# A change to a kernel

A Trainium2 kernel in Tile for eight cores. Each change is traced through the code before it is run; then its result is given, and at the end why.

## The inputs

From the reference program:

~~~python
kernel_name = 'mk_decoder_postln_d1_seqx_r8_1b9ce9'
~~~

The reference program's inputs, by name, type and shape, before any split over the cores:

~~~text
x: bfloat16 [32, 64, 512]
ctx_4096: bfloat16 [32, 64, 512]
mask_BxSxS2_ff1: bfloat16 [32, 64, 64]
L0_attn_Wq: bfloat16 [512, 512]
L0_attn_bq: bfloat16 [512]
L0_attn_Wk: bfloat16 [512, 512]
L0_attn_bk: bfloat16 [512]
L0_attn_Wv: bfloat16 [512, 512]
L0_attn_bv: bfloat16 [512]
L0_attn_Wo: bfloat16 [512, 512]
L0_attn_bo: bfloat16 [512]
L0_xattn_wq: bfloat16 [512, 4096]
L0_xattn_wk: bfloat16 [512, 1024]
L0_xattn_wv: bfloat16 [512, 1024]
L0_xattn_wo: bfloat16 [4096, 512]
L0_ffn_gate_w: bfloat16 [16, 512]
L0_ffn_bias: bfloat16 [16]
L0_ffn_Wg: bfloat16 [16, 256, 512]
L0_ffn_Wu: bfloat16 [16, 256, 512]
L0_ffn_Wd: bfloat16 [16, 512, 256]
L0_ffn_Sg: bfloat16 [256, 512]
L0_ffn_Su: bfloat16 [256, 512]
L0_ffn_Sd: bfloat16 [512, 256]
~~~

## The kernel

This version passes the check below. Lines that stand in the diff are not repeated here, as marked.

~~~python
import math
import numpy as np
import ml_dtypes
import concourse.bass as bass
import concourse.tile as tile
from concourse import mybir
BF = mybir.dt.bfloat16
F32 = mybir.dt.float32
AF = mybir.ActivationFunctionType
ALU = mybir.AluOpType
AX = mybir.AxisListType
ALL = [list(range(8))]
CORES = ("core_a", "core_b", "hbm")
NEG = -1e30
EPS = 1e-5
def input_shard_spec():
    s = (CORES, None, None)
    return {
        "x": s,
        "ctx_4096": s,
        "mask_BxSxS2_ff1": s,
        "L0_ffn_Wg": s,
        "L0_ffn_Wu": s,
        "L0_ffn_Wd": s,
    }
def _tables():
    bf = ml_dtypes.bfloat16
    ident = np.eye(128, dtype=np.float32)
    q = np.arange(128)[:, None] % 64
    k = np.arange(64)[None, :]
    causal = np.where(k <= q, 0.0, NEG).astype(np.float32)
    inv = 1.0 / 10000.0 ** (np.arange(0, 128, 2, dtype=np.float32) / 128)
    ang = inv[:, None].astype(np.float32) * np.arange(64, dtype=np.float32)[None, :]
    cos = np.concatenate([np.cos(ang)] * 2, 0)
    sin = np.concatenate([np.sin(ang)] * 2, 0)
    cb = np.concatenate([ident, causal, cos, sin], 1).astype(bf)
    par = (np.arange(128) // 16) % 2
    cf = np.concatenate([ident, (par == 0)[:, None], (par == 1)[:, None]], 1).astype(np.float32)
    return cb, cf
def bc(ap, dim, n):
    ap = ap.unsqueeze(dim)
    sh = list(ap.shape)
    sh[dim] = n
    return ap.broadcast_to(sh)
def kernel(tc, ins, outs):
    nc = tc.nc
    ins = {k: v[tuple(slice(None) for _ in v.shape)] for k, v in ins.items()}
    outs = [o[tuple(slice(None) for _ in o.shape)] for o in outs]
    V, S, P, G = nc.vector, nc.scalar, nc.tensor, nc.gpsimd
    cbn, cfn = _tables()
# ... lines 51 to 56 stand in the diff
        tc.sbuf_pool(name="act", bufs=1) as act,
# ... lines 58 to 71 stand in the diff
        cosT = cb[:, 192:256]
        sinT = cb[:, 256:320]
        nat = {}
# ... lines 75 to 84 stand in the diff
        nc.scalar.dma_start(out=bqk[0:4, :], in_=ins["L0_attn_bq"].rearrange("(o p) -> o p", p=128))
# ... lines 86 to 95 stand in the diff
        nc.sync.dma_start(out=wv[:], in_=ins["L0_xattn_wv"].rearrange("(c p) n -> p c n", p=128))
        mk = act.tile([128, 2, 64], BF, name="mk")
# ... lines 98 to 128 stand in the diff
                pt = ps("ptr", BF)
                v = pt[:, 0:ncol * n * 128].rearrange("p (c r) -> p c r", c=ncol)
# ... lines 131 to 153 stand in the diff
            mv = wkp.tile([128, 2], F32, tag="mv", name="mv")
            V.bn_aggr(mv[:], st[:])
            ve = wkp.tile([128, 1], F32, tag="ve", name="ve")
            V.tensor_scalar(ve[:], mv[:, 1:2], EPS, None, ALU.add)
# ... lines 158 to 263 stand in the diff
            S.copy(ra[:], Aps.rearrange("p (n h k) -> p n h k", n=n, h=2))
            S.copy(rb[:], Bps.rearrange("p (n h k) -> p n h k", n=n, h=2))
            t1 = wkp.tile([128, 8, 64], BF, tag="t1", name="t1", bufs=1)
            t2 = wkp.tile([128, 8, 64], BF, tag="t2", name="t2", bufs=1)
            t3 = wkp.tile([128, 8, 64], BF, tag="t3", name="t3", bufs=1)
            t4 = wkp.tile([128, 8, 64], BF, tag="t4", name="t4", bufs=1)
            av = ra[:].rearrange("p n h k -> p (n h) k")
            bv = rb[:].rearrange("p n h k -> p (n h) k")
# ... lines 272 to 440 stand in the diff
            V.tensor_scalar(sg[:], th[:], 0.5, 0.5, ALU.mult, ALU.add)
            V.tensor_tensor(sg[:], sg[:], ebf[:], ALU.add)
            m8 = wkp.tile([128, 8], F32, tag="m8", name="m8")
            V.max(m8[:], sg[:])
            s4 = wkp.tile([128, 1], F32, tag="s4", name="s4")
            V.reduce_sum(s4[:], m8[:, 0:4], axis=AX.X)
            V.tensor_scalar(s4[:], s4[:], 1e-20, None, ALU.add)
            r4 = wkp.tile([128, 1], F32, tag="r4", name="r4")
            V.reciprocal(r4[:], s4[:])
# ... lines 450 to 472 stand in the diff
                    o = mat * 256 + i * 128
                    for c in range(4):
                        P.matmul(gu[:, o:o + 128], ww[:, c, i * 128:(i + 1) * 128], x2T[:, t, c, :],
                                 start=(c == 0), stop=(c == 3))
# ... lines 477 to 496 stand in the diff
            yb = wkp.tile([128, 512], BF, tag="xb", name="yb")
            V.tensor_scalar(yb[:], xp[:], mv[:, 0:1], rs[:], ALU.subtract, ALU.mult)
            every = big.tile([128, 8, 512], BF, offset=(96 + 8 * t) * KB, name=f"every{t}")
            with tc.collective(replica_groups=ALL, shared_outs=[every[:]], sems=1) as cc:
# ... lines 501 to 503 stand in the diff
~~~

## The check

Each version is built for the chip and then run in the instruction-level simulator with its race detector on. The run must end, and the outputs must be finite and agree with the reference within bounds. A version can fail by a data race, a semaphore race, a deadlock, NaN or inf, wrong values, a read of memory that it has not written, or a refusal by the build. The simulator fills memory that was never written with NaN and refuses most reads of bytes that still belong to an earlier tile. Tile gives a tile its slot at its first write; tiles of one tag take their slots in the order in which the code first writes them, while other ready work may be reordered; a deadlock over slots is found when the kernel is built. The race detector takes semaphore waits and drains, with what follows from them, as order. Queue order serves between TensorE's matmuls and transposes, except in the row-tile case below; on another engine it does not order a compute instruction's write after an earlier compute instruction's read, whatever the distance. It also counts as data races, when nothing orders them, two engines on one PSUM bank and 32-partition quadrant, reads included; two matmuls from different row tiles of one tiling mode into one bank and quadrant; and two Pool instructions in which different Q7 cores both read or both write the same 16 partitions, the cores being counted from each operand's start partition. A wait on an engine's compute instruction covers its earlier compute instructions. Most reads of SBUF or PSUM bytes last written under another tensor's name are refused, padding included.

## Change 1, to the kernel above

~~~diff
--- before.py
+++ after.py
@@ -51,6 +51,7 @@
     cb_d = nc.inline_tensor(cbn, "const_bf")
     cf_d = nc.inline_tensor(cfn, "const_f32")
     KB = 1024
+    ET = mybir.EngineType
     with (
         tc.sbuf_pool(name="big", bufs=1) as big,
         tc.sbuf_pool(name="cst", bufs=1) as cst,
@@ -58,14 +59,15 @@
         tc.sbuf_pool(name="wk", bufs=2) as wkp,
         tc.psum_pool(name="ps", bufs=6) as psp,
         tc.psum_pool(name="acc", bufs=2) as accp,
+        tc.manual_schedule(engines={ET.PE, ET.DVE, ET.Activation, ET.Pool, ET.SP}),
     ):
         def ps(name="b", dt=F32):
             return psp.tile([128, 512] if dt == F32 else [128, 1024], dt, tag="ps", name=name)
+        xf = ins["x"].flatten_outer_dims()
+        cxf = ins["ctx_4096"].flatten_outer_dims()
         cb = cst.tile([128, 320], BF, name="cb")
         nc.sync.dma_start(out=cb[:], in_=cb_d[:, :])
         xn = big.tile([128, 2, 512], BF, offset=80 * KB, name="xn")
-        xf = ins["x"].flatten_outer_dims()
-        cxf = ins["ctx_4096"].flatten_outer_dims()
         nc.scalar.dma_start(out=xn[:], in_=xf.rearrange("(t p) d -> p t d", p=128))
         ident = cb[:, 0:128]
         causal = cb[:, 128:192]
@@ -75,10 +77,11 @@
         wT = {}
         for i, nm in enumerate(("q", "k", "v", "o")):
             wT[nm] = big.tile([128, 4, 512], BF, offset=i * 4 * KB, name="wT_" + nm)
-        for i, nm in enumerate(("q", "k", "v", "o")):
-            nt = big.tile([128, 4, 512], BF, offset=(16 + 4 * (i % 2)) * KB, name="nat_" + nm)
-            nc.sync.dma_start(out=nt[:], in_=ins["L0_attn_W" + nm].rearrange("(o p) d -> p o d", p=128))
-            nat[nm] = nt
+            nat[nm] = big.tile([128, 4, 512], BF, offset=(16, 20, 40, 44)[i] * KB, name="nat_" + nm)
+        def load_nat(nm):
+            nc.sync.dma_start(out=nat[nm][:], in_=ins["L0_attn_W" + nm].rearrange("(o p) d -> p o d", p=128))
+        load_nat("q")
+        load_nat("k")
         cf = cst.tile([128, 130], F32, name="cf")
         nc.scalar.dma_start(out=cf[:], in_=cf_d[:, :])
         bqk = cst.tile([8, 128], BF, name="bqk")
@@ -86,10 +89,12 @@
         nc.scalar.dma_start(out=bqk[4:8, :], in_=ins["L0_attn_bk"].rearrange("(o p) -> o p", p=128))
         bvb = cst.tile([128, 512], BF, name="bvb")
         nc.scalar.dma_start(out=bvb[:], in_=ins["L0_attn_bv"].partition_broadcast(128))
-        bob = cst.tile([128, 512], BF, name="bob")
+        bob = cst.tile([128, 512], BF, tag="bob", name="bob")
         nc.scalar.dma_start(out=bob[:], in_=ins["L0_attn_bo"].partition_broadcast(128))
+        load_nat("v")
+        load_nat("o")
         cx = big.tile([128, 2, 512], BF, offset=82 * KB, name="cx")
-        nc.scalar.dma_start(out=cx[:], in_=cxf.rearrange("(t p) d -> p t d", p=128))
+        nc.sync.dma_start(out=cx[:], in_=cxf.rearrange("(t p) d -> p t d", p=128))
         wk = big.tile([128, 4, 1024], BF, offset=24 * KB, name="wk")
         nc.sync.dma_start(out=wk[:], in_=ins["L0_xattn_wk"].rearrange("(c p) n -> p c n", p=128))
         wv = big.tile([128, 4, 1024], BF, offset=32 * KB, name="wv")
@@ -98,31 +103,32 @@
         nc.scalar.dma_start(
             out=mk[:], in_=ins["mask_BxSxS2_ff1"].flatten_outer_dims().rearrange("(t p) k -> p t k", p=128)
         )
-        gw = cst.tile([16, 512], BF, name="gw")
-        nc.scalar.dma_start(out=gw[:], in_=ins["L0_ffn_gate_w"][:, :])
         ebb = cst.tile([128, 16], BF, name="ebb")
         nc.scalar.dma_start(out=ebb[:], in_=ins["L0_ffn_bias"].partition_broadcast(128))
         wq = []
+        wqd = ins["L0_xattn_wq"].rearrange("(c p) n -> p c n", p=128)
         for g, off in enumerate((48, 56, 64, 72)):
-            w = big.tile([128, 4, 1024], BF, offset=off * KB, name=f"wq{g}")
-            wq.append(w)
-        wqd = ins["L0_xattn_wq"].rearrange("(c p) n -> p c n", p=128)
+            wq.append(big.tile([128, 4, 1024], BF, offset=off * KB, name=f"wq{g}"))
         def load_wq(g):
             nc.sync.dma_start(out=wq[g][:], in_=wqd[:, :, g * 1024:(g + 1) * 1024])
-        load_wq(0)
-        load_wq(1)
-        wo = big.tile([128, 32, 512], BF, offset=96 * KB, name="wo")
+        wod = ins["L0_xattn_wo"].rearrange("(h p) d -> p h d", p=128)
+        wos = [big.tile([128, 16, 512], BF, offset=96 * KB, name="wo0"), None]
+        def load_wo(i):
+            if i:
+                wos[1] = big.tile([128, 16, 512], BF, offset=112 * KB, name="wo1")
+            nc.sync.dma_start(out=wos[i][:], in_=wod[:, i * 16:(i + 1) * 16, :])
         myT = big.tile([128, 2, 3, 1024], BF, offset=134 * KB, name="myT")
         moe = [None, None]
         shw = big.tile([128, 3, 1024], BF, offset=128 * KB, name="shw")
+        def cpv(out, in_):
+            V.tensor_copy(out, in_)
+        def cps(out, in_):
+            S.copy(out, in_)
         evn = [0]
-        def evac(out, in_):
+        def alt(out, in_):
             evn[0] += 1
-            if evn[0] % 2:
-                V.tensor_copy(out, in_)
-            else:
-                S.copy(out, in_)
-        def transT(dst, src, nrow, ncol):
+            (cpv if evn[0] % 2 else cps)(out, in_)
+        def transT(dst, src, nrow, ncol, ev):
             per = 1024 // (ncol * 128)
             for r0 in range(0, nrow, per):
                 n = min(per, nrow - r0)
@@ -131,23 +137,15 @@
                 for c in range(ncol):
                     for r in range(n):
                         P.transpose(v[:, c, r * 128:(r + 1) * 128], src[:, r0 + r, c * 128:(c + 1) * 128], ident)
-                evac(dst[:, :, r0 * 128:(r0 + n) * 128], v)
+                ev(dst[:, :, r0 * 128:(r0 + n) * 128], v)
         xT = big.tile([128, 4, 256], BF, offset=84 * KB, name="xT")
-        transT(xT, xn, 2, 4)
-        pb = ps("pb", BF)
-        P.transpose(pb[:, 0:8], bqk[:, :], cb[0:8, 0:8])
+        xres = act.tile([128, 2, 512], F32, name="xres")
+        x1 = xres
+        x2 = xres
+        x1T = act.tile([128, 2, 4, 128], BF, name="x1T")
+        x2T = x1T
+        mh = cst.tile([128, 1], F32, name="mh")
         bcol = cst.tile([128, 8], F32, name="bcol")
-        V.tensor_copy(bcol[:], pb[:, 0:8])
-        for nm in ("q", "k", "v"):
-            transT(wT[nm], nat[nm], 4, 4)
-        xres = act.tile([128, 2, 512], F32, name="xres")
-        for t in range(2):
-            G.tensor_tensor(xres[:, t, :], xn[:, t, :], bob[:], ALU.add)
-        mh = cst.tile([128, 1], F32, name="mh")
-        G.memset(mh[:], -0.5)
-        x1 = xres
-        x1T = act.tile([128, 2, 4, 128], BF, name="x1T")
-        x2 = xres
         def ln_stats(src):
             st = wkp.tile([128, 6], F32, tag="st", name="st")
             V.bn_stats(st[:], src)
@@ -158,106 +156,124 @@
             rs = wkp.tile([128, 1], F32, tag="rs", name="rs")
             G.tensor_tensor(rs[:], ve[:], mh[:], ALU.pow)
             return mv, rs
-        def self_attn(t):
-            tok = slice(t * 128, (t + 1) * 128)
-            qps, kps, vps = ps("qps"), ps("kps"), ps("vps")
+        SA = [dict(), dict()]
+        so = lambda t, off: int((112 + 7.5 * t + off) * KB)
+        def s_q(t):
+            d = SA[t]
+            qps = ps("qps")
             for o in range(4):
                 for c in range(4):
-                    P.matmul(qps[:, o * 128:(o + 1) * 128], wT["q"][:, c, o * 128:(o + 1) * 128], xT[:, c, tok],
-                             start=(c == 0), stop=(c == 3))
-            qT = big.tile([128, 4, 128], BF, offset=int((96 + 12 * t + 0) * KB), name=f"qT{t}")
-            V.tensor_tensor(qT[:], qps[:].rearrange("p (o k) -> p o k", o=4),
-                            bc(bcol[:, 0:4], 2, 128), ALU.add)
+                    P.matmul(qps[:, o * 128:(o + 1) * 128], wT["q"][:, c, o * 128:(o + 1) * 128],
+                             xT[:, c, t * 128:(t + 1) * 128], start=(c == 0), stop=(c == 3))
+            d["qT"] = qT = big.tile([128, 4, 128], BF, offset=so(t, 0), name=f"qT{t}")
+            V.tensor_tensor(qT[:], qps[:].rearrange("p (o k) -> p o k", o=4), bc(bcol[:, 0:4], 2, 128), ALU.add)
+        def s_k(t):
+            d = SA[t]
+            kps = ps("kps")
             for o in range(4):
                 for c in range(4):
-                    P.matmul(kps[:, o * 128:(o + 1) * 128], wT["k"][:, c, o * 128:(o + 1) * 128], xT[:, c, tok],
-                             start=(c == 0), stop=(c == 3))
-            kT = big.tile([128, 4, 2, 64], BF, offset=int((96 + 12 * t + 1) * KB), name=f"kT{t}")
+                    P.matmul(kps[:, o * 128:(o + 1) * 128], wT["k"][:, c, o * 128:(o + 1) * 128],
+                             xT[:, c, t * 128:(t + 1) * 128], start=(c == 0), stop=(c == 3))
+            kT = big.tile([128, 4, 2, 64], BF, offset=so(t, 1), name=f"kT{t}")
             V.tensor_tensor(kT[:], kps[:].rearrange("p (o h k) -> p o h k", o=4, h=2),
                             bc(bc(bcol[:, 4:8], 2, 2), 3, 64), ALU.add)
-            kEO = big.tile([128, 4, 2, 2, 64], BF, offset=int((96 + 12 * t + 2) * KB), name=f"kEO{t}")
+            d["kEO"] = kEO = big.tile([128, 4, 2, 2, 64], BF, offset=so(t, 2), name=f"kEO{t}")
             for pr in range(2):
                 V.tensor_scalar(kEO[:, :, :, pr, :], kT[:], cf[:, 128 + pr:129 + pr], None, ALU.mult)
-            for c in range(4):
-                P.matmul(vps[:], xT[:, c, tok], wT["v"][:, c, :], start=(c == 0), stop=(c == 3))
-            Va = big.tile([128, 32, 17], BF, offset=int((96 + 12 * t + 4) * KB), name=f"Va{t}")
-            Vs = big.tile([128, 32, 17], BF, offset=int((96 + 12 * t + 5.5) * KB), name=f"Vs{t}")
+        def s_v(t):
+            d = SA[t]
+            vps = ps("vps")
+            for c in range(4):
+                P.matmul(vps[:], xT[:, c, t * 128:(t + 1) * 128], wT["v"][:, c, :], start=(c == 0), stop=(c == 3))
+            Va = d["Va"] = big.tile([128, 32, 17], BF, offset=so(t, 4), name=f"Va{t}")
+            Vs = d["Vs"] = big.tile([128, 32, 17], BF, offset=so(t, 5.25), name=f"Vs{t}")
             G.memset(Va[:, :, 16:17], 1.0)
             G.memset(Vs[:, :, 16:17], 1.0)
             V.tensor_tensor(Va[:, :, 0:16], vps[:].rearrange("p (h d) -> p h d", d=16),
                             bvb[:].rearrange("p (h d) -> p h d", d=16), ALU.add)
             S.copy(Vs[0:64, :, 0:16], Va[64:128, :, 0:16])
             S.copy(Vs[64:128, :, 0:16], Va[0:64, :, 0:16])
-            sc = []
-            for m in range(4):
-                s = ps("sc")
-                P.matmul(s[:].rearrange("p (h k) -> p h k", k=64), ident,
-                         bc(causal, 1, 8), start=True, stop=False, skip_group_check=True)
-                sc.append(s)
+        def s_sc(t, mm):
+            d = SA[t]
+            if mm == 0:
+                d["Pm"] = big.tile([128, 4, 8, 64], BF, offset=(40 + 4 * t) * KB, name=f"Pm{t}")
+                d["mx"] = wkp.tile([128, 4, 8], F32, tag="mx", name="mx")
+            qT, kEO, Pm, mx = d["qT"], d["kEO"], d["Pm"], d["mx"]
+            sc = {}
+            for m in (2 * mm, 2 * mm + 1):
+                sc[m] = ps("sc")
+                P.matmul(sc[m][:].rearrange("p (h k) -> p h k", k=64), ident, bc(causal, 1, 8),
+                         start=True, stop=False, skip_group_check=True)
             for c in range(4):
                 for hb in range(2):
-                    for m in range(4):
+                    for m in sc:
                         P.matmul(sc[m][hb * 64:(hb + 1) * 64, c * 128:(c + 1) * 128],
                                  qT[32 * m:32 * m + 32, c, hb * 64:(hb + 1) * 64],
                                  kEO[32 * m:32 * m + 32, c, hb, :, :].rearrange("p a k -> p (a k)"),
                                  start=False, stop=True, skip_group_check=True)
-            Pm = big.tile([128, 4, 8, 64], BF, offset=(40 + 4 * t) * KB, name=f"Pm{t}")
-            mx = wkp.tile([128, 4, 8], F32, tag="mx", name="mx")
-            for m in range(4):
+            for m in sc:
                 v = sc[m][:].rearrange("p (h k) -> p h k", k=64)
                 V.reduce_max(mx[:, m, :], v, axis=AX.X)
                 V.tensor_tensor(Pm[:, m], v, bc(mx[:, m, :], 2, 64), ALU.subtract)
                 S.activation(Pm[:, m], Pm[:, m], AF.Exp, scale=0.25)
-            PT = big.tile([128, 4, 4, 128], BF, offset=(88 + 4 * t) * KB, name=f"PT{t}")
-            for mm in range(2):
-                pt = ps("pt", BF)
-                for i in range(8):
-                    m, c = mm * 2 + i // 4, i % 4
-                    P.transpose(pt[:, i * 128:(i + 1) * 128],
-                                Pm[:, m, 2 * c:2 * c + 2, :].rearrange("p a k -> p (a k)"), ident)
-                evac(PT[:, 2 * mm:2 * mm + 2], pt[:].rearrange("p (m c k) -> p m c k", m=2, c=4))
-            att = big.tile([128, 512], BF, offset=int((96 + 12 * t + 7) * KB), name=f"att{t}")
-            ov = [ps("o0"), ps("o1")]
-            for m in range(4):
+        def s_tr(t, mm, ev):
+            d = SA[t]
+            if mm == 0:
+                d["PT"] = big.tile([128, 4, 4, 128], BF, offset=(88 + 4 * t) * KB, name=f"PT{t}")
+            Pm, PT = d["Pm"], d["PT"]
+            pt = ps("pt", BF)
+            for i in range(8):
+                m, c = mm * 2 + i // 4, i % 4
+                P.transpose(pt[:, i * 128:(i + 1) * 128],
+                            Pm[:, m, 2 * c:2 * c + 2, :].rearrange("p a k -> p (a k)"), ident)
+            ev(PT[:, 2 * mm:2 * mm + 2], pt[:].rearrange("p (m c k) -> p m c k", m=2, c=4))
+        def s_pv(t, mm):
+            d = SA[t]
+            if mm == 0:
+                d["ov"] = [ps("o0"), ps("o1")]
+            ov, PT = d["ov"], d["PT"]
+            for m in (2 * mm, 2 * mm + 1):
                 for c in range(4):
                     for hb in range(2):
                         for pr in range(2):
-                            vx = Va if pr == hb else Vs
+                            vx = d["Va"] if pr == hb else d["Vs"]
                             i = m * 4 + c
                             P.matmul(ov[pr][hb * 64:(hb + 1) * 64, i * 17:(i + 1) * 17],
                                      PT[pr * 64:(pr + 1) * 64, m, c, hb * 64:(hb + 1) * 64],
                                      vx[pr * 64:(pr + 1) * 64, c * 8 + m * 2 + pr, :],
                                      start=True, stop=True)
+            if mm == 0:
+                return
+            att = d["att"] = big.tile([128, 512], BF, offset=so(t, 0), name=f"att{t}")
             for pr in range(2):
                 o = ov[pr][:, 0:272].rearrange("p (m c d) -> p m c d", m=4, c=4)
                 rs = wkp.tile([128, 4, 4], F32, tag="rsm", name="rsm")
                 V.reciprocal(rs[:], o[:, :, :, 16])
                 V.tensor_tensor(att[:].rearrange("p (c m a d) -> p a m c d", c=4, m=4, a=2)[:, pr],
                                 o[:, :, :, 0:16], bc(rs[:], 3, 16), ALU.mult)
-            aT = big.tile([128, 4, 128], BF, offset=int((96 + 12 * t + 8) * KB), name=f"aT{t}")
+        def s_at(t):
+            d = SA[t]
+            aT = d["aT"] = big.tile([128, 4, 128], BF, offset=so(t, 1), name=f"aT{t}")
             pt = ps("pat", BF)
             for c in range(4):
-                P.transpose(pt[:, c * 128:(c + 1) * 128], att[:, c * 128:(c + 1) * 128], ident)
+                P.transpose(pt[:, c * 128:(c + 1) * 128], d["att"][:, c * 128:(c + 1) * 128], ident)
             S.copy(aT[:], pt[:, 0:512].rearrange("p (c k) -> p c k", c=4))
+        def s_wo(t):
+            d = SA[t]
             op = ps("op")
             for c in range(4):
-                P.matmul(op[:], aT[:, c, :], wT["o"][:, c, :], start=(c == 0), stop=(c == 3))
+                P.matmul(op[:], d["aT"][:, c, :], wT["o"][:, c, :], start=(c == 0), stop=(c == 3))
             xp = wkp.tile([128, 512], F32, tag="xp", name="xp")
             V.tensor_tensor(xp[:], op[:], xres[:, t, :], ALU.add)
             mv, rs = ln_stats(xp[:])
-            xb = wkp.tile([128, 512], BF, tag="xb", name="xb")
+            d["xb"] = xb = wkp.tile([128, 512], BF, tag="xb", name="xb")
             V.tensor_scalar(xb[:], xp[:], mv[:, 0:1], rs[:], ALU.subtract, ALU.mult)
-            G.tensor_scalar(x1[:, t, :], xp[:], mv[:, 0:1], rs[:], ALU.subtract, ALU.mult)
+            V.tensor_scalar(x1[:, t, :], xp[:], mv[:, 0:1], rs[:], ALU.subtract, ALU.mult)
+        def s_x1(t):
             pt = ps("pxt", BF)
             for c in range(4):
-                P.transpose(pt[:, c * 128:(c + 1) * 128], xb[:, c * 128:(c + 1) * 128], ident)
+                P.transpose(pt[:, c * 128:(c + 1) * 128], SA[t]["xb"][:, c * 128:(c + 1) * 128], ident)
             S.copy(x1T[:, t], pt[:, 0:512].rearrange("p (c k) -> p c k", c=4))
-        transT(wT["o"], nat["o"], 4, 4)
-        self_attn(0)
-        self_attn(1)
-        load_wq(2)
-        load_wq(3)
-        nc.sync.dma_start(out=wo[:], in_=ins["L0_xattn_wo"].rearrange("(h p) d -> p h d", p=128))
         def rope(Aps, Bps, n, dA, dB):
             ra = wkp.tile([128, 4, 2, 64], BF, tag="ra", name="ra")
             rb = wkp.tile([128, 4, 2, 64], BF, tag="rb", name="rb")
@@ -272,169 +288,172 @@
             cv = bc(cosT, 1, 8)
             sv = bc(sinT, 1, 8)
             V.tensor_tensor(t1[:], av, cv, ALU.mult)
+            V.tensor_tensor(t4[:], av, sv, ALU.mult)
             V.tensor_tensor(t2[:], bv, sv, ALU.mult)
+            V.tensor_tensor(t3[:], bv, cv, ALU.mult)
             V.tensor_tensor(dA, t1[:].rearrange("p a k -> p (a k)"), t2[:].rearrange("p a k -> p (a k)"), ALU.subtract)
-            V.tensor_tensor(t3[:], bv, cv, ALU.mult)
-            V.tensor_tensor(t4[:], av, sv, ALU.mult)
             V.tensor_tensor(dB, t3[:].rearrange("p a k -> p (a k)"), t4[:].rearrange("p a k -> p (a k)"), ALU.add)
         cT = big.tile([128, 4, 256], BF, offset=86 * KB, name="cT")
-        transT(cT, cx, 2, 4)
         kA = act.tile([128, 2, 4, 128], BF, name="kA")
         kB = act.tile([128, 2, 4, 128], BF, name="kB")
         VAs = [big.tile([128, 1024], BF, offset=(146 + 4 * t) * KB, name=f"VA{t}") for t in range(2)]
         VSs = [big.tile([128, 1024], BF, offset=(148 + 4 * t) * KB, name=f"VS{t}") for t in range(2)]
         mb = act.tile([128, 2, 64], BF, name="mb")
-        V.tensor_scalar(mb[:], mk[:], 0.0, NEG, ALU.is_equal, ALU.mult)
-        def cross_kv(t):
+        def c_k(t):
             tok = slice(t * 128, (t + 1) * 128)
             A, B = ps("ka"), ps("kb")
-            for g in range(4):
-                for half, dst in ((0, A), (1, B)):
+            for half, dst in ((0, A), (1, B)):
+                for g in range(4):
                     for c in range(4):
                         for i in range(2):
                             o = g * 256 + i * 128 + half * 64
                             P.matmul(dst[i * 64:(i + 1) * 64, g * 128:(g + 1) * 128], wk[:, c, o:o + 64],
                                      cT[:, c, tok], start=(c == 0), stop=(c == 3))
             rope(A[:], B[:], 4, kA[:, t].rearrange("p g k -> p (g k)"), kB[:, t].rearrange("p g k -> p (g k)"))
-            for nh in range(2):
-                vp = ps("vp")
-                for c in range(4):
-                    P.matmul(vp[:], cT[:, c, tok], wv[:, c, nh * 512:(nh + 1) * 512], start=(c == 0), stop=(c == 3))
-                S.copy(VAs[t][:, nh * 512:(nh + 1) * 512], vp[:])
-                S.copy(VSs[t][0:64, nh * 512:(nh + 1) * 512], vp[64:128, :])
-                V.tensor_copy(VSs[t][64:128, nh * 512:(nh + 1) * 512], vp[0:64, :])
-        cross_kv(0)
-        cross_kv(1)
+        def c_v(t, nh):
+            tok = slice(t * 128, (t + 1) * 128)
+            vp = ps("vp")
+            for c in range(4):
+                P.matmul(vp[:], cT[:, c, tok], wv[:, c, nh * 512:(nh + 1) * 512], start=(c == 0), stop=(c == 3))
+            S.copy(VAs[t][:, nh * 512:(nh + 1) * 512], vp[:])
+            S.copy(VSs[t][0:64, nh * 512:(nh + 1) * 512], vp[64:128, :])
+            S.copy(VSs[t][64:128, nh * 512:(nh + 1) * 512], vp[0:64, :])
         mn = [0]
         def mnat(shape):
             mn[0] += 1
             return big.tile(shape, BF, offset=(16 + 2 * (mn[0] % 4)) * KB, name=f"mnat{mn[0]}")
-        def trans_moe(j):
-            for i, nm in enumerate(("Wg", "Wu")):
-                nt = mnat([128, 2, 512])
-                nc.sync.dma_start(out=nt[:], in_=ins["L0_ffn_" + nm][j].rearrange("(r p) d -> p r d", p=128))
-                transT(myT[:, j, i].rearrange("p (c r) -> p c r", c=4), nt, 2, 4)
-            nt = mnat([128, 4, 256])
-            nc.sync.dma_start(out=nt[:], in_=ins["L0_ffn_Wd"][j].rearrange("(r p) d -> p r d", p=128))
-            transT(myT[:, j, 2].rearrange("p (c r) -> p c r", c=2), nt, 4, 2)
+        pend = []
+        def load_moe(srcs):
+            for dst, src, fl in srcs:
+                nt = mnat([128, 2, 512] if fl == 4 else [128, 4, 256])
+                nc.sync.dma_start(out=nt[:], in_=src.rearrange("(r p) d -> p r d", p=128))
+                pend.append((dst, nt, fl))
+        def trans_pend(n, ev):
+            for _ in range(n):
+                dst, nt, fl = pend.pop(0)
+                transT(dst.rearrange("p (c r) -> p c r", c=fl), nt, 2 if fl == 4 else 4, fl, ev)
         def bcast(j):
             moe[j] = big.tile([128, 8, 3, 1024], BF, offset=48 * j * KB, name=f"moe{j}")
             with tc.collective(replica_groups=ALL, shared_outs=[moe[j][:]], sems=1) as cc:
                 src = myT[:, j].rearrange("p a b -> p (a b)")
                 dst = moe[j][:].rearrange("p r a b -> p r (a b)")
-                inc = cc.remote_dma_broadcast_einops(dst, src, remote_sem=cc.sems[0], repeat="R p f -> S p R f")
+                cc.remote_dma_broadcast_einops(dst, src, remote_sem=cc.sems[0], repeat="R p f -> S p R f")
                 cc.wait_inc(cc.sems[0], 16, acquire=[moe[j][:]])
-        trans_moe(0)
-        trans_moe(1)
-        for i, nm in enumerate(("Sg", "Su")):
-            nt = mnat([128, 2, 512])
-            nc.sync.dma_start(out=nt[:], in_=ins["L0_ffn_" + nm].rearrange("(r p) d -> p r d", p=128))
-            transT(shw[:, i].rearrange("p (c r) -> p c r", c=4), nt, 2, 4)
-        nt = mnat([128, 4, 256])
-        nc.sync.dma_start(out=nt[:], in_=ins["L0_ffn_Sd"].rearrange("(r p) d -> p r d", p=128))
-        transT(shw[:, 2].rearrange("p (c r) -> p c r", c=2), nt, 4, 2)
-        bcast(0)
         gwT = cst.tile([128, 4, 16], F32, name="gwT")
-        pg = ps("pg", BF)
-        for c in range(4):
-            P.transpose(pg[:, c * 16:(c + 1) * 16], gw[:, c * 128:(c + 1) * 128], cb[0:16, 0:16])
-        V.tensor_copy(gwT[:], pg[:, 0:64].rearrange("p (c e) -> p c e", c=4))
         ebf = cst.tile([128, 16], F32, name="ebf")
-        V.tensor_copy(ebf[:], ebb[:])
-        x2T = x1T
         cwbs = [None, None]
-        def cross(t):
-            wop = accp.tile([128, 512], F32, tag="acc", name="wop")
-            for gp in range(2):
-                qA, qB = [], []
-                for g2 in range(2):
-                    g = gp * 2 + g2
-                    A, B = ps("qa"), ps("qb")
+        wops = [None, None]
+        U = {}
+        def x_q(t, gp):
+            d = U[t, gp] = dict(qA=[], qB=[])
+            for g2 in range(2):
+                g = gp * 2 + g2
+                A, B = ps("qa"), ps("qb")
+                for half, dst in ((0, A), (1, B)):
                     for j in range(4):
-                        for half, dst in ((0, A), (1, B)):
-                            for c in range(4):
-                                for i in range(2):
-                                    o = i * 512 + j * 128 + half * 64
-                                    P.matmul(dst[i * 64:(i + 1) * 64, j * 128:(j + 1) * 128],
-                                             wq[g][:, c, o:o + 64], x1T[:, t, c, :],
-                                             start=(c == 0), stop=(c == 3))
-                    a = wkp.tile([128, 4, 128], BF, tag=f"qA{g2}", name="qA", bufs=1)
-                    b = wkp.tile([128, 4, 128], BF, tag=f"qB{g2}", name="qB", bufs=1)
-                    rope(A[:], B[:], 4, a[:].rearrange("p g k -> p (g k)"), b[:].rearrange("p g k -> p (g k)"))
-                    qA.append(a)
-                    qB.append(b)
-                sc = []
+                        for c in range(4):
+                            for i in range(2):
+                                o = i * 512 + j * 128 + half * 64
+                                P.matmul(dst[i * 64:(i + 1) * 64, j * 128:(j + 1) * 128],
+                                         wq[g][:, c, o:o + 64], x1T[:, t, c, :], start=(c == 0), stop=(c == 3))
+                a = wkp.tile([128, 4, 128], BF, tag=f"qA{g2}", name="qA")
+                b = wkp.tile([128, 4, 128], BF, tag=f"qB{g2}", name="qB")
+                rope(A[:], B[:], 4, a[:].rearrange("p g k -> p (g k)"), b[:].rearrange("p g k -> p (g k)"))
+                d["qA"].append(a)
+                d["qB"].append(b)
+        def x_sc(t, gp):
+            d = U[t, gp]
+            sc = []
+            for rr in range(2):
+                s = ps("xsc")
+                P.matmul(s[:].rearrange("p (h k) -> p h k", k=64), ident, bc(mb[:, t], 1, 8),
+                         start=True, stop=False, skip_group_check=True)
+                sc.append(s)
+            for g2 in range(2):
+                g = gp * 2 + g2
+                for j in range(4):
+                    for half in range(2):
+                        qq, kk = (d["qA"], kA) if half == 0 else (d["qB"], kB)
+                        for hb in range(2):
+                            for rr in range(2):
+                                i = g2 * 4 + j
+                                P.matmul(sc[rr][hb * 64:(hb + 1) * 64, i * 64:(i + 1) * 64],
+                                         qq[g2][rr * 64:(rr + 1) * 64, j, hb * 64:(hb + 1) * 64],
+                                         kk[rr * 64:(rr + 1) * 64, t, g, hb * 64:(hb + 1) * 64],
+                                         start=False, stop=(half == 1), skip_group_check=True)
+            d["Pm"] = Pm = wkp.tile([128, 2, 8, 64], BF, tag="xPm", name="xPm")
+            mx = wkp.tile([128, 2, 8], F32, tag="xmx", name="xmx")
+            sm = wkp.tile([128, 2, 8], F32, tag="xsm", name="xsm")
+            rc = wkp.tile([128, 2, 8], F32, tag="xrc", name="xrc")
+            for rr in range(2):
+                v = sc[rr][:].rearrange("p (h k) -> p h k", k=64)
+                V.reduce_max(mx[:, rr, :], v, axis=AX.X)
+                V.tensor_tensor(Pm[:, rr], v, bc(mx[:, rr, :], 2, 64), ALU.subtract)
+                S.activation(Pm[:, rr], Pm[:, rr], AF.Exp, scale=1.0 / math.sqrt(128.0))
+            for rr in range(2):
+                V.reduce_sum(sm[:, rr, :], Pm[:, rr], axis=AX.X)
+                V.reciprocal(rc[:, rr, :], sm[:, rr, :])
+                G.tensor_tensor(Pm[:, rr], Pm[:, rr], bc(rc[:, rr, :], 2, 64), ALU.mult)
+        def x_tr(t, gp):
+            d = U[t, gp]
+            d["PT"] = PT = wkp.tile([128, 2, 4, 128], BF, tag="xPT", name="xPT")
+            pt = ps("xpt", BF)
+            for rr in range(2):
+                for i in range(4):
+                    P.transpose(pt[:, (rr * 4 + i) * 128:(rr * 4 + i + 1) * 128],
+                                d["Pm"][:, rr, 2 * i:2 * i + 2, :].rearrange("p a k -> p (a k)"), ident)
+            for rr in range(2):
+                (cpv if rr else cps)(PT[:, rr], pt[:, rr * 512:(rr + 1) * 512].rearrange("p (i k) -> p i k", i=4))
+        def x_pv(t, gp):
+            d = U[t, gp]
+            PT = d["PT"]
+            d["oT"] = []
+            for g2 in range(2):
+                g = gp * 2 + g2
+                oT = wkp.tile([128, 2, 2, 2, 128], BF, tag="oT", name="oT")
+                ov = [ps("xo0"), ps("xo1")]
                 for rr in range(2):
-                    s = ps("xsc")
-                    P.matmul(s[:].rearrange("p (h k) -> p h k", k=64), ident, bc(mb[:, t], 1, 8),
-                             start=True, stop=False, skip_group_check=True)
-                    sc.append(s)
-                for g2 in range(2):
-                    g = gp * 2 + g2
-                    for j in range(4):
-                        for half in range(2):
-                            qq, kk = (qA, kA) if half == 0 else (qB, kB)
-                            for hb in range(2):
-                                for rr in range(2):
-                                    i = g2 * 4 + j
-                                    P.matmul(sc[rr][hb * 64:(hb + 1) * 64, i * 64:(i + 1) * 64],
-                                             qq[g2][rr * 64:(rr + 1) * 64, j, hb * 64:(hb + 1) * 64],
-                                             kk[rr * 64:(rr + 1) * 64, t, g, hb * 64:(hb + 1) * 64],
-                                             start=False, stop=(half == 1), skip_group_check=True)
-                Pm = wkp.tile([128, 2, 8, 64], BF, tag="xPm", name="xPm")
-                mx = wkp.tile([128, 2, 8], F32, tag="xmx", name="xmx")
-                sm = wkp.tile([128, 2, 8], F32, tag="xsm", name="xsm")
-                rc = wkp.tile([128, 2, 8], F32, tag="xrc", name="xrc")
+                    kv = 2 * g + rr
+                    for hb in range(2):
+                        for jp in range(2):
+                            vx = VAs[t] if jp == hb else VSs[t]
+                            o = ov[jp][:].rearrange("p (r j h k) -> p r j h k", r=2, j=2, h=2)
+                            P.matmul(o[:, rr, :, hb, :],
+                                     vx[jp * 64:(jp + 1) * 64, kv * 128:(kv + 1) * 128],
+                                     PT[jp * 64:(jp + 1) * 64, rr, g2 * 2:g2 * 2 + 2, hb * 64:(hb + 1) * 64],
+                                     start=True, stop=True)
+                for jp in range(2):
+                    (cpv if jp else cps)(oT[:, :, :, jp, :], ov[jp][:].rearrange("p (r j k) -> p r j k", r=2, j=2))
+                d["oT"].append(oT)
+        def x_wo(t, gp):
+            d = U[t, gp]
+            if gp == 0:
+                wops[t] = accp.tile([128, 512], F32, tag="acc", name="wop")
+            for g2 in range(2):
+                g = gp * 2 + g2
                 for rr in range(2):
-                    v = sc[rr][:].rearrange("p (h k) -> p h k", k=64)
-                    V.reduce_max(mx[:, rr, :], v, axis=AX.X)
-                    V.tensor_tensor(Pm[:, rr], v, bc(mx[:, rr, :], 2, 64), ALU.subtract)
-                    S.activation(Pm[:, rr], Pm[:, rr], AF.Exp, scale=1.0 / math.sqrt(128.0))
-                    V.reduce_sum(sm[:, rr, :], Pm[:, rr], axis=AX.X)
-                    V.reciprocal(rc[:, rr, :], sm[:, rr, :])
-                    G.tensor_tensor(Pm[:, rr], Pm[:, rr], bc(rc[:, rr, :], 2, 64), ALU.mult)
-                PT = wkp.tile([128, 2, 4, 128], BF, tag="xPT", name="xPT")
-                pt = ps("xpt", BF)
-                for rr in range(2):
-                    for i in range(4):
-                        P.transpose(pt[:, (rr * 4 + i) * 128:(rr * 4 + i + 1) * 128],
-                                    Pm[:, rr, 2 * i:2 * i + 2, :].rearrange("p a k -> p (a k)"), ident)
-                evac(PT[:], pt[:].rearrange("p (r i k) -> p r i k", r=2, i=4))
-                for g2 in range(2):
-                    g = gp * 2 + g2
-                    oT = wkp.tile([128, 2, 2, 2, 128], BF, tag="oT", name="oT")
-                    ov = [ps("xo0"), ps("xo1")]
-                    for rr in range(2):
-                        kv = 2 * g + rr
-                        for hb in range(2):
-                            for jp in range(2):
-                                vx = VAs[t] if jp == hb else VSs[t]
-                                o = ov[jp][:].rearrange("p (r j h k) -> p r j h k", r=2, j=2, h=2)
-                                P.matmul(o[:, rr, :, hb, :],
-                                         vx[jp * 64:(jp + 1) * 64, kv * 128:(kv + 1) * 128],
-                                         PT[jp * 64:(jp + 1) * 64, rr, g2 * 2:g2 * 2 + 2, hb * 64:(hb + 1) * 64],
-                                         start=True, stop=True)
-                    for jp in range(2):
-                        evac(oT[:, :, :, jp, :], ov[jp][:].rearrange("p (r j k) -> p r j k", r=2, j=2))
-                    for rr in range(2):
-                        for jj in range(2):
-                            for jp in range(2):
-                                h = (2 * g + rr) * 4 + jj * 2 + jp
-                                P.matmul(wop[:], oT[:, rr, jj, jp, :], wo[:, h, :],
-                                         start=(h == 0), stop=(h == 31))
+                    for jj in range(2):
+                        for jp in range(2):
+                            h = (2 * g + rr) * 4 + jj * 2 + jp
+                            P.matmul(wops[t][:], d["oT"][g2][:, rr, jj, jp, :], wos[h // 16][:, h % 16, :],
+                                     start=(h == 0), stop=(h == 31))
+        R = [dict(), dict()]
+        def x_ln(t):
             xp = wkp.tile([128, 512], F32, tag="xp", name="xp2")
-            V.tensor_tensor(xp[:], wop[:], x1[:, t, :], ALU.add)
+            V.tensor_tensor(xp[:], wops[t][:], x1[:, t, :], ALU.add)
             mv, rs = ln_stats(xp[:])
             V.tensor_scalar(x2[:, t, :], xp[:], mv[:, 0:1], rs[:], ALU.subtract, ALU.mult)
+        def x_t2(t):
             pt = ps("p2t")
             for c in range(4):
                 P.transpose(pt[:, c * 128:(c + 1) * 128], x2[:, t, c * 128:(c + 1) * 128], cf[:, 0:128])
-            x2f = wkp.tile([128, 4, 128], F32, tag="x2f", name="x2f", bufs=1)
+            x2f = R[t]["x2f"] = wkp.tile([128, 4, 128], F32, tag="xp", name="x2f")
+            S.copy(x2f[:], pt[:].rearrange("p (c k) -> p c k", c=4))
             V.tensor_copy(x2T[:, t], pt[:].rearrange("p (c k) -> p c k", c=4))
-            S.copy(x2f[:], pt[:].rearrange("p (c k) -> p c k", c=4))
+        def r_gate(t):
             lp = ps("lp")
             for c in range(4):
-                P.matmul(lp[:, 0:16], x2f[:, c, :], gwT[:, c, :], start=(c == 0), stop=(c == 3))
+                P.matmul(lp[:, 0:16], R[t]["x2f"][:, c, :], gwT[:, c, :], start=(c == 0), stop=(c == 3))
             th = wkp.tile([128, 16], F32, tag="th", name="th")
             S.activation(th[:], lp[:, 0:16], AF.Tanh, scale=0.5)
             sg = wkp.tile([128, 16], F32, tag="sgm", name="sgm")
@@ -450,23 +469,22 @@
             cw = wkp.tile([128, 16], F32, tag="cw", name="cw")
             V.tensor_scalar(cw[:], sg[:], m8[:, 3:4], None, ALU.is_ge)
             V.tensor_tensor(cw[:], cw[:], sg[:], ALU.mult)
-            cwh = wkp.tile([128, 16], BF, tag="cwh", name="cwh")
+            cwh = R[t]["cwh"] = wkp.tile([128, 16], BF, tag="cwh", name="cwh")
             V.tensor_scalar(cwh[:], cw[:], r4[:], None, ALU.mult)
+        def r_cwb(t):
             cwb = cwbs[t] = big.tile([128, 16, 128], BF, offset=(146 + 4 * t) * KB, name=f"cwb{t}")
             for q in range(4):
                 cp = ps("cwp")
                 for e in range(4):
                     ee = q * 4 + e
-                    P.matmul(cp[:, e * 128:(e + 1) * 128], cwh[:, ee:ee + 1].broadcast_to([128, 128]), ident,
+                    P.matmul(cp[:, e * 128:(e + 1) * 128], R[t]["cwh"][:, ee:ee + 1].broadcast_to([128, 128]), ident,
                              start=True, stop=True)
-                S.copy(cwb[:, q * 4:(q + 1) * 4, :], cp[:].rearrange("p (e k) -> p e k", e=4))
-        cross(0)
-        cross(1)
-        bcast(1)
-        def expert(t, acc, w, e, first, last):
+                alt(cwb[:, q * 4:(q + 1) * 4, :], cp[:].rearrange("p (e k) -> p e k", e=4))
+        accs = [None, None]
+        Z = []
+        def e_gu(t, w, e, first=False, last=False):
             wg = w[:, 0].rearrange("p (c r) -> p c r", c=4)
             wu = w[:, 1].rearrange("p (c r) -> p c r", c=4)
-            wd = w[:, 2].rearrange("p (c r) -> p c r", c=2)
             gu = ps("gu")
             for mat, ww in ((0, wg), (1, wu)):
                 for i in range(2):
@@ -477,20 +495,19 @@
             sg = wkp.tile([128, 2, 128], BF, tag="sg", name="sg", bufs=3)
             S.activation(sg[:], gu[:, 0:256].rearrange("p (i k) -> p i k", i=2), AF.Silu)
             if e is not None:
-                G.tensor_tensor(sg[:], sg[:], bc(cwbs[t][:, e, :], 1, 2), ALU.mult)
+                V.tensor_tensor(sg[:], sg[:], bc(cwbs[t][:, e, :], 1, 2), ALU.mult)
             z = wkp.tile([128, 2, 128], BF, tag="z", name="z", bufs=3)
             V.tensor_tensor(z[:], gu[:, 256:512].rearrange("p (i k) -> p i k", i=2), sg[:], ALU.mult)
+            Z.append((t, w, z, first, last))
+        def e_dn():
+            t, w, z, first, last = Z.pop(0)
+            wd = w[:, 2].rearrange("p (c r) -> p c r", c=2)
+            if first:
+                accs[t] = accp.tile([128, 512], F32, tag="acc", name=f"macc{t}")
             for i in range(2):
-                P.matmul(acc[:], z[:, i, :], wd[:, i, :], start=(first and i == 0), stop=(last and i == 1))
-        accs = [accp.tile([128, 512], F32, tag="acc", name=f"macc{t}") for t in range(2)]
-        for t in range(2):
-            expert(t, accs[t], shw, None, True, False)
-        for j in range(2):
-            for t in range(2):
-                for r in range(8):
-                    expert(t, accs[t], moe[j][:, r], 2 * r + j, False, j == 1 and r == 7)
+                P.matmul(accs[t][:], z[:, i, :], wd[:, i, :], start=(first and i == 0), stop=(last and i == 1))
         of = outs[0].flatten_outer_dims().rearrange("(r t p) d -> t p r d", r=8, t=2)
-        for t in range(2):
+        def final(t):
             xp = wkp.tile([128, 512], F32, tag="xp", name="xp3")
             V.tensor_tensor(xp[:], accs[t][:], x2[:, t, :], ALU.add)
             mv, rs = ln_stats(xp[:])
@@ -501,3 +518,114 @@
                 cc.remote_dma_broadcast_einops(every[:], yb[:], remote_sem=cc.sems[0], repeat="R p f -> S p R f")
                 cc.wait_inc(cc.sems[0], 16, acquire=[every[:]])
             nc.sync.dma_start(out=of[t], in_=every[:])
+        G.memset(mh[:], -0.5)
+        transT(xT, xn, 2, 4, cpv)
+        pb = ps("pb", BF)
+        P.transpose(pb[:, 0:8], bqk[:, :], cb[0:8, 0:8])
+        V.tensor_copy(bcol[:], pb[:, 0:8])
+        for t in range(2):
+            G.tensor_tensor(xres[:, t, :], xn[:, t, :], bob[:], ALU.add)
+        transT(wT["q"], nat["q"], 4, 4, alt)
+        transT(wT["k"], nat["k"], 4, 4, alt)
+        s_q(0)
+        transT(wT["v"], nat["v"], 4, 4, cps)
+        s_k(0)
+        s_q(1)
+        s_sc(0, 0)
+        s_v(0)
+        s_sc(0, 1)
+        s_k(1)
+        gw = cst.tile([16, 512], BF, tag="bob", name="gw")
+        nc.sync.dma_start(out=gw[:], in_=ins["L0_ffn_gate_w"][:, :])
+        load_wq(0)
+        load_moe([(myT[:, 0, 0], ins["L0_ffn_Wg"][0], 4), (myT[:, 0, 1], ins["L0_ffn_Wu"][0], 4),
+                  (myT[:, 0, 2], ins["L0_ffn_Wd"][0], 2)])
+        load_wq(1)
+        transT(wT["o"], nat["o"], 4, 4, cps)
+        transT(cT, cx, 2, 4, cps)
+        s_sc(1, 0)
+        s_v(1)
+        s_tr(0, 0, cps)
+        c_v(0, 0)
+        s_tr(0, 1, cps)
+        s_pv(0, 0)
+        s_pv(0, 1)
+        s_sc(1, 1)
+        c_v(0, 1)
+        s_at(0)
+        trans_pend(2, cps)
+        load_moe([(myT[:, 1, 0], ins["L0_ffn_Wg"][1], 4), (myT[:, 1, 1], ins["L0_ffn_Wu"][1], 4)])
+        s_wo(0)
+        s_tr(1, 0, cps)
+        trans_pend(1, cps)
+        load_moe([(myT[:, 1, 2], ins["L0_ffn_Wd"][1], 2), (shw[:, 0], ins["L0_ffn_Sg"], 4)])
+        s_tr(1, 1, cps)
+        s_pv(1, 0)
+        s_pv(1, 1)
+        V.tensor_scalar(mb[:], mk[:], 0.0, NEG, ALU.is_equal, ALU.mult)
+        c_k(0)
+        s_x1(0)
+        s_at(1)
+        c_v(1, 0)
+        s_wo(1)
+        load_wo(0)
+        load_wq(2)
+        trans_pend(2, cps)
+        load_moe([(shw[:, 1], ins["L0_ffn_Su"], 4), (shw[:, 2], ins["L0_ffn_Sd"], 2)])
+        load_wq(3)
+        load_wo(1)
+        c_v(1, 1)
+        c_k(1)
+        s_x1(1)
+        x_q(0, 0)
+        trans_pend(4, cps)
+        bcast(0)
+        pg = ps("pg", BF)
+        for c in range(4):
+            P.transpose(pg[:, c * 16:(c + 1) * 16], gw[:, c * 128:(c + 1) * 128], cb[0:16, 0:16])
+        S.copy(gwT[:], pg[:, 0:64].rearrange("p (c e) -> p c e", c=4))
+        S.copy(ebf[:], ebb[:])
+        x_q(0, 1)
+        x_sc(0, 0)
+        x_q(1, 0)
+        x_tr(0, 0)
+        x_sc(0, 1)
+        x_pv(0, 0)
+        x_wo(0, 0)
+        x_q(1, 1)
+        bcast(1)
+        x_tr(0, 1)
+        x_sc(1, 0)
+        x_pv(0, 1)
+        x_wo(0, 1)
+        x_ln(0)
+        x_tr(1, 0)
+        x_sc(1, 1)
+        x_pv(1, 0)
+        x_t2(0)
+        x_wo(1, 0)
+        r_gate(0)
+        e_gu(0, shw, None, first=True)
+        x_tr(1, 1)
+        x_pv(1, 1)
+        r_cwb(0)
+        x_wo(1, 1)
+        x_ln(1)
+        seq = [(j, r) for j in range(2) for r in range(8)]
+        for n, (j, r) in enumerate(seq):
+            e_gu(0, moe[j][:, r], 2 * r + j, last=(n == 15))
+            e_dn()
+            if n == 2:
+                x_t2(1)
+            if n == 4:
+                r_gate(1)
+            if n == 6:
+                r_cwb(1)
+        e_gu(1, shw, None, first=True)
+        e_dn()
+        final(0)
+        for n, (j, r) in enumerate(seq):
+            e_gu(1, moe[j][:, r], 2 * r + j, last=(n == 15))
+            e_dn()
+        e_dn()
+        final(1)
~~~

### Trace

1. Hunks in order.
 - Lines 51-59: adds `ET` and `tc.manual_schedule(...)` over PE, DVE, Activation, Pool and SP, so code order becomes engine order.
 - Lines 75-98: `nat` v/o move to 40/44 KB. `bob` gets an explicit tag, shared later by `gw`. `cx` moves to the sync queue.
 - Lines 98-131: `wo` is split into `wo0` (96 KB) and `wo1` (112 KB). `evac` becomes `cpv`/`cps`/`alt`.
 - Lines 131-158: `bcol`, `x1T`, `xres` and `mh` are declared early.
 - Self-attention becomes `s_q` to `s_x1`, at offsets `so(t, off)`. The x1 write moves from Pool to Vector.
 - `rope` is reordered, and `c_k`, `c_v` put `half` or `nh` outside.
 - MoE loads go through `pend`. The cross part becomes `x_*`, with `qA`/`qB` at bufs 2 and `x2f` in tag `xp`.
 - Experts are split into `e_gu`/`e_dn` through `Z`, and a flat driver is added.

2. Does an in-order engine program hold a slot cycle? For that, some tile's first write must not stand behind, in the code, the last use of the tile whose slot or bytes it takes. The following steps check every tag and offset.

3. PSUM has 6 + 2 one-bank slots, eight in all.
 - The widest `ps` users hold two tiles at once: `s_sc` (`sc[2mm]`, `sc[2mm+1]`), `s_pv` (`o0`, `o1`), `c_k` (`A`, `B`), `x_q` (`A`, `B`), `x_sc` (two `xsc`) and `x_pv` (`xo0`, `xo1`).
 - `s_pv(0, 0)` leaves `ov` open, but `s_pv(0, 1)` follows immediately and reads it out.
 - `s_pv(1, 0)` and `s_pv(1, 1)` do the same; every `ps` tile outside `s_pv` is read inside its own function or, for `pb` and `pg`, right after its transposes in the driver. No open tile is outrun by six allocations.

4. Tag `acc`, bufs 2: `wop0` is taken at `x_wo(0, 0)` and `wop1` at `x_wo(1, 0)`. `macc0` is taken in the first `e_dn`, after `x_ln(0)` and `x_ln(1)`.
 - `Z` trips: `e_gu(0, shw)` leaves one entry. Trip n=0 adds r=0 and pops shw with `first`, so `accs[0]` exists. At n=7, r=7 of j=0 is added and r=6 is popped. At n=15 entry 14 is popped.
 - `e_gu(1, shw)` then `e_dn` pops entry 15 with `last`, and `final(0)` follows.
 - The second loop's first pop is shw for t=1, creating `macc1` in `wop1`'s slot. The closing `e_dn` pops entry 15 before `final(1)`.
 - At most two `z` are pending, against bufs 3.

5. Tag `xp`, bufs 2: s_wo0 (slot 0), s_wo1 (1), xp2 t0 (0), x2f t0 (1), xp2 t1 (0), x2f t1 (1), then xp3 twice. `x2f` t0 is last read in `r_gate(0)`, before `x2f` t1 at n=2. `x2f` t1 is read at n=4, before `xp3`. Bytes match: 4·128·4 = 2048 = 512·4.

6. Tags `qA0..qB1`, bufs 2: units are (0,0), (0,1), (1,0), (1,1). `x_q(1, 0)` reuses the slot of (0,0) and follows `x_sc(0, 0)`. `x_q(1, 1)` follows `x_sc(0, 1)`.
 - `xPm`: `x_sc(1, 0)` follows `x_tr(0, 0)`, and `x_sc(1, 1)` follows `x_tr(0, 1)`.
 - `xPT`: `x_tr(1, 0)` follows `x_pv(0, 0)`, and `x_tr(1, 1)` follows `x_pv(0, 1)`.
 - `oT` is two per unit, and every `x_pv` comes after the preceding unit's `x_wo`. All four orders hold.

7. `gw` over `bob`: are `bob`'s readers done in code order? Both `G.tensor_tensor(xres[:, t, :], xn[:, t, :], bob[:], ALU.add)` precede the `gw` DMA. The transposes read only the 16 written partitions.

8. Offsets in `big`, in KB.
 - `Pm0` 40-44 lies over `nat_v`: `transT(wT["v"], ...)` precedes `s_sc(0, 0)`. `Pm1` 44-48 lies over `nat_o`: its transposes precede `s_sc(1, 0)`.
 - `so`, t=0: qT 112, kT 113, kEO 114-116, Va 116 to 117.0625, Vs 117.25 to 118.3125. t=1 starts at 119.5 and ends at 125.8125. There is no overlap, and all lies under `wo1` 112-128, loaded after `s_wo(1)`.
 - `att` over qT: `s_sc(t, 1)` precedes `s_pv(t, 1)`. `aT` over kT: kT's only reader is the kEO build.

9. `mnat` offsets are 18, 20, 22, 16, 18, 20, 22, 16, 18.
 - Loads 1-3 follow the q/k transposes. `trans_pend(2)` frees 1 and 2 before loads 4 and 5. `trans_pend(1)` frees 3 before 6 and 7. `trans_pend(2)` frees 4 and 5 before 8 and 9. `trans_pend(4)` takes 6 to 9.
 - All nine pops match. `shw` and both `myT` halves are written before `bcast(0)`.

10. `moe0` 0-48 covers wT, mnat, wk, wv and Pm. The last readers (`s_wo(1)`, `c_v(1, 1)`, `c_k(1)`, `trans_pend(4)`, `s_tr(1, 1)`) all precede `bcast(0)`. `moe1` 48-96 covers wq to PT; `x_q(1, 1)` stands directly before `bcast(1)`. `cwb0` over VA0/VS0 follows `x_pv(0, 1)`, and `cwb1` follows `x_pv(1, 1)`. `every` 96-112 lies over `wo0`, whose last reader is `x_wo(1, 0)` (h from 0 to 15).
 Can a collective wait block a peer? All cores run the same order, and nothing before a broadcast needs that broadcast's arrival. Thus no cross-core cycle appears.

11. Space, bytes per partition.
 - `big`: 154·1024 = 157696.
 - `cst`: 640+544+256+1024+1024+32+32+32+256+64 = 3904.
 - `act`: 4096+3·2048+256+256 = 10752.
 - `wk`: stats 256, ra/rb 4096, t1-t4 4096, qA/qB 8192, mx 256, rsm 128, xp 4096, xb 2048, xPm 4096, xmx/xsm/xrc 384, xPT 4096, oT 4096, gate tags 640, sg+z 3072, giving 39552.
 - Total 211904. The Trainium skill's SBUF page leaves about 208 KiB, about 212,800 bytes, once the descriptor scratch is taken off, so about 900 bytes remain. The change is +4096 − 2048 (`x2f`) − 1024 (`gw`) = +1024. It fits, narrowly.

12. Accumulation: in `c_k` and `x_q`, i=0 and i=1 interleave over c in one bank. The outputs are partitions 0-63 and 64-127, different quadrants. The PSUM page says `first_mm` clears bits only in the bank and quadrants it writes, so neither open group is cleared. Later column groups start after the earlier ones finish, and data is kept.

13. Row tiles: `sc[m]` takes K rows 32m only, `ov[pr]` rows 64·pr, xsc `sc[rr]` rows 64·rr, and x_pv `ov[jp]` rows 64·jp. Each of these tiles sees one row tile; the identity matmul uses the full array. No two row tiles of one mode meet in one tile.

14. Two engines on one bank: `x_tr` reads `pt` by Scalar then Vector, and `x_t2` likewise. Tile serializes same-bank pairs of two engines within a tensor, reads included, and the manual order does not remove semaphores.

15. In-place x1: Vector reads `xres[:, t, :]` into `xp`, then writes `x1[:, t, :]`. Between them Pool's `pow` waits on Vector's `ve`, and Vector waits on `rs`. That return wait orders the write after the read. The `rope` reorder keeps t1..t4 as separate tiles, each written before its use.

16. Legality and first writes: the copies new to Scalar read PSUM or SBUF and write SBUF. The partition-shifted `S.copy(VSs[t][64:128...], vp[0:64, :])` moves between whole quadrants. Pool touches SBUF only. `mb`, `gwT`, `ebf`, `wos[1]` and `cwbs[1]` (n=6) are all written before their readers in driver order.

17. No fault found. The riskiest new access is `moe0` landing on 0-48 KB; it is closed by `c_v(1, 1)`, `c_k(1)` and `trans_pend(4, cps)` standing before `bcast(0)`. What remains open is the margin of about 900 bytes and how collectives sit in a manual schedule. The forecast is a pass.

Verdict before the run: it passes the check (chance of passing: 80 in 100).

### Result

The version passed the check.

## Why change 1 passed

A near version read memory that it had not written, or went out of bounds:

~~~text
concourse.bass_interp.WorkerFailure: Worker process crashed during simulation: 1 (exit code 1), 2 (exit code 1), 3 (exit code 1), 4 (exit code 1), 5 (exit code 1), 6 (exit code 1), 7 (exit code 1), 8 (exit code 1)
Worker 1 raised RuntimeError: Attempt to read data for sbuf tensor shw_155 (id: 31) accessed memory that's uninitialized
(The other workers' errors are in this exception's `raised`, and on stderr.)
~~~

From that version to this one:

~~~diff
--- before.py
+++ after.py
@@ -571,4 +571,5 @@
         load_wo(0)
         load_wq(2)
+        trans_pend(2, cps)
         load_moe([(shw[:, 1], ins["L0_ffn_Su"], 4), (shw[:, 2], ins["L0_ffn_Sd"], 2)])
         load_wq(3)
@@ -578,5 +579,5 @@
         s_x1(1)
         x_q(0, 0)
-        trans_pend(5, cps)
+        trans_pend(4, cps)
         bcast(0)
         pg = ps("pg", BF)
~~~

The version holds because `pend` is emptied exactly. `load_moe` queues 3, 2, 2 and 2 entries, nine in all. The driver pops `trans_pend(2, cps)`, `trans_pend(1, cps)`, `trans_pend(2, cps)` and `trans_pend(4, cps)`, again nine. The ninth entry is `(shw[:, 2], ins["L0_ffn_Sd"], 2)`, and its transposes and evacuation are the only writer of that part of `shw`.

The near version lacks the middle `trans_pend(2, cps)` and ends with `trans_pend(5, cps)`: 2 + 1 + 5 = 8 pops. The `L0_ffn_Sd` tile then stays in `pend`, `shw[:, 2]` is never written, and `wd = w[:, 2]` in `e_dn` for the shared expert reads it. The message names `shw` as uninitialized; it does not name the slice, but the count leaves only that one.

The added call also comes before `load_moe([(shw[:, 1], ...` and so frees the `mnat` bytes at 16 and 18 KB (entries 4 and 5) ahead of loads 8 and 9, which reuse them.

The deciding rule is the check's: most reads need an earlier write of those bytes under that name. The pop count itself comes from the code.

On a chip. No chip run of this version is shown, and a pass in the simulator leaves that open.

The trace in hindsight. The forecast was right. Step 9 decided it: it walked the nine loads against the pops 2, 1, 2 and 4 and had `shw` written before `bcast(0)`, which is exactly where the near version fails by one pop.

Step 2 overstates: the steps that follow do not check every tag. Tag `xb`, bufs 2, whose tiles outlive `s_wo`, is never walked; it holds, because `s_x1(0)` and `s_x1(1)` read both tiles before `final(0)` writes `yb` in that tag. Recounted: nine `mnat` offsets from 18 to 18, 211904 bytes in the four SBUF pools, about 900 bytes left of about 212,800, sixteen routed experts plus the shared one per token tile.

The result settles the two doubts left open in step 17: the space fits, and the collectives build and run under `tc.manual_schedule`. Step 17 named `moe0` over 0-48 KB as the riskiest access; its closing lines hold too. By the settled rule, `cc.wait_inc` as called here holds no engine by itself, which supports step 10.

To carry over. When loads and the transposes that consume them are decoupled through a queue such as `pend`, count pushes against pops over the whole driver, and check that the last entry's destination is written before its first reader and that the pop of each reused staging slot does not wait, directly or through queue order, on its reload, since the reload waits for that pop.
